# Image and text embedding, transformer block and routed mixture of experts

A Trainium2 kernel in raw Bass, and a series of changes to it. Each change is traced through the code, then its result is given.

The kernel runs batches of 384 tokens through gray-scale edge features, text embeddings, 16-head attention, a shared feed-forward part and then a mixture of experts over all tokens. Each engine has its own instruction program, and only semaphores order the engines; `Signal.at(batch, n)` turns a batch and a step into a semaphore count. In every batch the body goes through 24 steps in which TensorE fills three rotating PSUM banks, and ScalarE and VectorE empty them into SBUF. After the last batch, Pool gathers the rows of each expert tile and scatters the results into `out` with an accumulating DMA, using two buffers that alternate by tile parity. Buffers such as `rest`, `smax` and `slot_i` are reused in every group or tile, so each reuse has to stand behind the last reader.

## The inputs

The reference program's inputs, by name, type and shape:

~~~text
x: float32 [8, 3, 256, 256]
x_txt: int32 [8, 128]
L0_tok_scharr: float32 [2, 1, 3, 3]
L0_txt_base_weight: float32 [256, 8000]
L0_txt_lora_A: float32 [8000, 16]
L0_txt_lora_B: float32 [16, 256]
L0_attn_w_qkv: float32 [768, 256]
L0_attn_w_out: float32 [256, 256]
L0_ffn_router_DE: float32 [256, 8]
L0_ffn_w1_eDF: float32 [8, 256, 704]
L0_ffn_w3_eDF: float32 [8, 256, 704]
L0_ffn_w2_eFD: float32 [8, 704, 256]
L0_ffn_ws1_DF: float32 [256, 704]
L0_ffn_ws3_DF: float32 [256, 704]
L0_ffn_ws2_FD: float32 [704, 256]
~~~

## The kernel

This version passes the check below. Parts that the changes do not touch are left out, as marked.

~~~python
from contextlib import ExitStack
import concourse.bass as bass
from concourse import mybir
ALU = mybir.AluOpType
ACT = mybir.ActivationFunctionType
AX = mybir.AxisListType
F32 = mybir.dt.float32
F32R = mybir.dt.float32r
BF16 = mybir.dt.bfloat16
I32 = mybir.dt.int32
P = 128
EPS = 1e-5
GRAY = (0.2989, 0.587, 0.114)
USES = [
    (0, "attn_back", 3, -1), (0, "shift", 1, 0),
    (1, "xT", 0, 1), (1, "xT", 1, 1),
    (2, "attnT", 0, -1), (2, "attnT", 1, -1),
    (3, "qk", 0, 1), (4, "qk", 2, 1), (5, "qk", 1, 1), (5, "qk", 3, 1),
    (6, "shift", 2, 0), (6, "proj", 0, -1), (7, "proj", 1, -1), (7, "proj", 2, -1),
    (8, "attn_back", 0, 0),
    (9, "x2T", 0, -1), (9, "x2T", 1, -1),
    (10, "router", 0, -1),
# ... lines 23 to 35 left out
BANK = {(what, n): i % 3 for i, (_, what, n, _) in enumerate(USES)}
PROLOGUE = [("loraT", 0), ("loraT", 1), ("lora", 0), ("lora", 1), ("lora", 2), ("lora", 3),
# ... lines 38 to 41 left out
PLACE = {("qk", 0): 0, ("qk", 2): 1, ("qk", 1): 2, ("qk", 3): 3}
HALVES = 24
class Signal:
    def __init__(self, sem, per, by=1):
        self.sem, self.per, self.by = sem, per, by
    def at(self, batch, n=None):
        return (batch * self.per + (self.per if n is None else n + 1)) * self.by
def embed_block_moe_kernel(nc, x, x_txt, scharr, base_rows, lora_A, lora_B, w_qkvT, w_outT, router,
                           w1, w3, w2, ws1, ws3, ws2, out):
    NB, C, IMG, D = x.shape
    TXT = x_txt.shape[1]
    TOK = IMG + TXT
    NT = TOK // P
    HEADS = 16
    DH = D // HEADS
    VOCAB, RANK = lora_A.shape
    E, _, F = w1.shape
    NF = (F + P - 1) // P
    FT = [min(P, F - P * f) for f in range(NF)]
    DC = D // P
    G = 4
    NG = HEADS // G
    NTOK = NB * TOK
    COLS = NB * NT
    TILES = NTOK // P + E - 1
    HF = F // 2
    PARTS = [(0, 0), (0, 1), (0, 2), (1, 0), (1, 1), (2, 0)]
    KROWS = len(PARTS) * DH
    assert NT == 3 and DC == 2 and DH == 16 and KROWS + 3 <= P and HF <= 512 and HF % 2 == 0
    parts_dram = nc.dram_tensor("parts_dram", [3, 4, P, TOK], BF16).ap()
    shift_dram = nc.dram_tensor("shift_dram", [3, HEADS, TOK], BF16).ap()
    gated_dram = nc.dram_tensor("gated_dram", [NB, TOK, D], F32).ap()
    ctx = ExitStack()
    with ctx:
        def sb(name, shape, dt, scope=ctx):
            return scope.enter_context(nc.sbuf_tensor(name, shape, dt))
        def ps(name, shape, dt):
            return ctx.enter_context(nc.psum_tensor(name, shape, dt))
        def signal(name, per, by=1):
            return Signal(ctx.enter_context(nc.semaphore(name)), per, by)
        def sem(name):
            return ctx.enter_context(nc.semaphore(name))
# ... lines 84 to 102 left out
        def room(words):
            at[0] += words
            return arena[:, at[0] - words:at[0]]
# ... lines 106 to 175 left out
        KINDS = {"attn_back": 4, "shift": 4, "xT": 2, "attnT": 2, "qk": 4, "proj": 3, "x2T": 2,
# ... lines 177 to 240 left out
        rt_i = rest[:, 64:128].bitcast(I32)
        onehot = rest[:, 128:128 + COLS * E // 2].bitcast(BF16).rearrange("p (c e) -> p c e", c=COLS)
        tile_hot = attn[:, :, :].rearrange("p t d -> p (t d)")[:, 0:COLS * TILES].rearrange("p (c t) -> p c t", c=COLS)
        tile_val = mid_f[:, :, :].rearrange("p i t -> p (i t)")[:, 0:COLS * TILES].bitcast(BF16)\
            .rearrange("p (c i t) -> p c i t", c=COLS, i=2)
        slot_hot = xn[:, :, :].rearrange("p t d -> p (t d)").bitcast(BF16).rearrange("p (c s) -> p c s", c=12)
        slot_i = sb("slot_i", [P, 4], I32)
        minus_half = sb("minus_half", [P, NT], F32)
        gated_rows = gated_dram.rearrange("b t d -> (b t) d")
        out_rows = out.rearrange("b t d -> (b t) d")
        ids_in = sem("ids_in")
        taps_halved = sem("taps_halved")
        onehot_made = sem("onehot_made")
# ... lines 254 to 257 left out
        LOW_AT = {12 + f: f for f in range(NF)}
        def gray_rows(k):
            dy, dx = divmod(k, 3)
            return gray[:, dy:dy + 2, dx:dx + D]
        def uses_of(phase):
            if phase == "prologue":
                return [(None, what, n, 1) for what, n in PROLOGUE]
            front, back, core_ = phase != NB - 1 and phase != "end", phase != 0, phase != "end"
            return [u for u in USES if {1: front, 0: core_, -1: back}[u[3]]]
        def phase_before(phase):
            return {"prologue": None, 0: "prologue", "loop": "loop", NB - 2: "loop",
                    NB - 1: NB - 2, "end": NB - 1}[phase]
        def wait_bank(pe, phase, j, what, n):
# ... lines 271 to 284 left out
            batch = 0 if kind in ("lora", "loraT") else j - back + ahead
            pe.wait_ge(taken[kind].sem, taken[kind].at(batch, PLACE.get((kind, m), m)))
        def bank(what, n):
            return work[:, BANK[what, n], :]
        def head_rows(g):
            return g // 2, (g % 2) * G * DH
        block = ctx.enter_context(nc.Block())
        @block.sync
        def _(sp):
# ... lines 294 to 301 left out
            def load_halo(b):
                if isinstance(b, int) and b == 0:
                    sp.wait_ge(picture0_step, 3)
                else:
                    sp.wait_ge(product_added.sem, product_added.at(b - 1, 1))
                sp.dma_start(gray[1:P, 0, 1:D + 1], gray[0:P - 1, 2, 1:D + 1]).then_inc(halo_in.sem, 16)
                sp.dma_start(gray[0:P - 1, 3, 1:D + 1], gray[1:P, 1, 1:D + 1]).then_inc(halo_in.sem, 16)
            def write_parts(b):
# ... lines 310 to 312 left out
                for m in (0, 2, 1, 3):
                    sp.wait_ge(parts_made.sem, parts_made.at(b, PLACE["qk", m]))
                    sp.dma_start(parts_dram[:, m].rearrange("a p t -> p a t"), parts[:, :, m, :]
                                 ).then_inc(parts_out.sem, 16)
            def load_stack(b, g):
                sp.wait_ge(parts_out.sem, parts_out.at(b))
                sp.sem_inc(sp_passed, 1)
                if not (isinstance(b, int) and b == 0):
                    sp.wait_ge(st_made.sem, st_made.at(b - 1, 12 * g + 11))
                m, row = head_rows(g)
                for i, (pq, pk) in enumerate(PARTS):
                    for dst, part, tile in ((q_st, pq, m), (k_st, pk, 2 + m)):
                        sp.dma_start(dst[DH * i:DH * i + DH, G * g:G * g + G, :],
                                     parts_dram[part, tile, row:row + G * DH, :]
                                     .rearrange("(h d) t -> d h t", d=DH)).then_inc(stack_in[g].sem, 16)
            def move_shift(b, g):
                sp.wait_ge(taken["shift"].sem, taken["shift"].at(b, g))
                sp.dma_start(shift_dram[:, G * g:G * g + G, :], shift_T[:, :]).then_inc(shift_out.sem, 16)
                sp.wait_ge(shift_out.sem, shift_out.at(b, g))
                for a in range(3):
                    sp.dma_start(q_st[KROWS + a:KROWS + a + 1, G * g:G * g + G, :],
                                 shift_dram[a:a + 1, G * g:G * g + G, :]).then_inc(shift_in[g].sem, 16)
            def store_rows(dram, picture, text, b, done):
                pic = dram[bass.ds(b, 1), 0:IMG, :].rearrange("a (p r) d -> p (a r) d", r=2)
                sp.dma_start(pic, picture).then_inc(done.sem, 16)
                txt = dram[bass.ds(b, 1), IMG:TOK, :].rearrange("a p d -> p (a d)")
                sp.dma_start(txt, text).then_inc(done.sem, 16)
            def store_gated(b):
                sp.wait_ge(gated_made.sem, gated_made.at(b))
                store_rows(gated_dram, xn2[:, 0:2, :], xn2[:, 2, :], b, gated_out)
            def store_out(b):
                sp.wait_ge(taken["down"].sem, taken["down"].at(b))
                store_rows(out, h[:, bass.ds(b * NT, 2), :], h[:, bass.ds(b * NT + 2, 1), :].rearrange("p a d -> p (a d)"),
                           b, rows_out)
            def load_weight(i, dst, src):
                sp.dma_start(dst, src).then_inc(weights_in[i], 16)
            load_x(0)
            with nc.allow_non_contiguous_dma(reason="1024 token numbers"):
                sp.dma_start(ids[:, :], x_txt.rearrange("b t -> t b")).then_inc(ids_in, 16)
            sp.dma_start(lora_b, lora_B).then_inc(small_in, 16)
            sp.dma_start(taps[:, :, :].rearrange("p f k -> p (f k)"),
# ... lines 354 to 407 left out
            def load_expert(e):
                sl = e % 3
                sp.dma_start(wx[0][:, sl], w1[e].rearrange("(c p) n -> p c n", p=P)).then_inc(expert_in[e % 2], 16)
                sp.dma_start(wx[1][:, sl], w3[e].rearrange("(c p) n -> p c n", p=P)).then_inc(expert_in[e % 2], 16)
                sp.dma_start(wx[2][:, sl, 0:NF - 1], w2[e, 0:(NF - 1) * P, :].rearrange("(c p) n -> p c n", p=P)
                             ).then_inc(expert_in[e % 2], 16)
                sp.dma_start(wx[2][0:FT[-1], sl, NF - 1], w2[e, (NF - 1) * P:F, :]).then_inc(expert_in[e % 2], 16)
# ... lines 415 to 433 left out
        def _(pool):
            made_n = [0]
            def const(ins):
                made_n[0] += 1
                ins.then_inc(consts_made, 1)
            const(nc.gpsimd.memset(gray[:, :, :], 0.0))
            const(nc.gpsimd.memset(ident[:, :], 0.0))
            const(nc.gpsimd.memset(identb[:, :], 0.0))
            const(nc.gpsimd.memset(onesb[:, :], 1.0))
            pool.wait_ge(consts_made, made_n[0])
            const(nc.gpsimd.memset(k_st[KROWS:KROWS + 3], 1.0))
            pool.wait_ge(consts_made, made_n[0])
            const(nc.gpsimd.memset(v_sb, 1.0))
            const(nc.gpsimd.memset(minus_half[:, :], -0.5))
            pool.wait_ge(consts_made, made_n[0])
            const(nc.gpsimd.affine_select(out=ident[:, :], in_=ident[:, :], compare_op=ALU.not_equal, fill=1.0,
                                          base=0, pattern=[[-1, P]], channel_multiplier=1))
            const(nc.gpsimd.affine_select(out=identb[:, :], in_=identb[:, :], compare_op=ALU.not_equal, fill=1.0,
# ... lines 452 to 454 left out
            def add_product(b, n):
                pool.wait_ge(product_made.sem, product_made.at(b - 1, n))
                if not (isinstance(b, int) and b == 1 and n == 0):
                    pool.wait_ge(product_added.sem, product_added.at(b - 1, n - 1))
                into = gray[:, 1:3, 1:D + 1] if n < 2 else edge[:, (n - 2) // 8]
                nc.gpsimd.tensor_tensor(into, into, product[:, n % 2], ALU.add).then_inc(product_added.sem, 1)
            def norm_scale(which, b):
                pool.wait_ge(ln_aggr[which].sem, ln_aggr[which].at(b))
                pool.sem_inc(pool_passed, 1)
                nc.gpsimd.tensor_scalar(rstd[:, which, :], mv[:, which, :, 1], EPS, None, ALU.add
                                        ).then_inc(ln_rstd[which].sem, 1)
                pool.wait_ge(ln_rstd[which].sem, ln_rstd[which].at(b, 0))
                nc.gpsimd.tensor_tensor(rstd[:, which, :], rstd[:, which, :], minus_half[:, :], ALU.pow
                                        ).then_inc(ln_rstd[which].sem, 1)
            def low_mid(b, f):
                n = FT[f]
                pool.wait_ge(mid_high.sem, mid_high.at(b, f))
                nc.gpsimd.tensor_tensor(mid[1][0:n, f, :], mid_f[0:n, f % 2, :], mid[0][0:n, f, :].bitcast(F32),
                                        ALU.subtract).then_inc(mid_low.sem, 1)
            pool.wait_ge(ids_step, 3)
            for b in range(NB):
                nc.gpsimd.indirect_dma_start(h[:, NT * b + 2, :], None, base_rows[:, :],
                                             bass.IndirectOffsetOnAxis(ids[:, b:b + 1], 0)).then_inc(text_in, 16)
                nc.gpsimd.indirect_dma_start(lora_a[:, b, :], None, lora_A[:, :],
                                             bass.IndirectOffsetOnAxis(ids[:, b:b + 1], 0)).then_inc(lora_in, 16)
            norm_scale(0, 0)
            for n in range(18):
# ... lines 482 to 486 left out
            const(nc.gpsimd.memset(lower_e[:, :, :], 1.0))
            pool.wait_ge(consts_made, made_n[0])
            const(nc.gpsimd.affine_select(out=lower_e[:, :, :], in_=lower_e[:, :, :], compare_op=ALU.is_gt, fill=0.0,
                                          base=0, pattern=[[1, E], [-1, E]], channel_multiplier=0))
# ... lines 491 to 516 left out
            def gather(k, i):
                nc.gpsimd.indirect_dma_start(xg[:, i, :], None, gated_rows,
                                             bass.IndirectOffsetOnAxis(slot_i[:, i:i + 1], 0),
                                             bounds_check=NTOK - 1, oob_is_err=False).then_inc(row_in[i], 16)
            def pick_slots(k, i, n):
                nc.gpsimd.tensor_copy(slot_i[:, i:i + 1], slot_of[:, bass.ds(k, 1)]).then_inc(slot_picked, 1)
                pool.wait_ge(slot_picked, n)
                pool.sem_inc(pool_passed, 1)
            def scatter(k, i, n):
                if not (isinstance(k, int) and k < 2):
                    pool.wait_ge(row_out[i], (k - i) * 8)
                pick_slots(k, 2 + i, n)
                pool.wait_ge(e_y, k + 1)
                pool.sem_inc(pool_passed, 1)
                nc.gpsimd.indirect_dma_start(out_rows, bass.IndirectOffsetOnAxis(slot_i[:, 2 + i:3 + i], 0), y_e[:, i, :],
                                             None, bounds_check=NTOK - 1, oob_is_err=False, compute_op=ALU.add
                                             ).then_inc(row_out[i], 16)
            nc.gpsimd.memset(xg, 0.0).then_inc(row_cleared, 1)
            pool.wait_ge(row_cleared, 1)
            pool.wait_ge(routed, 1)
            pool.wait_ge(gated_out.sem, gated_out.at(NB - 1))
            pool.wait_ge(rows_out.sem, rows_out.at(NB - 1))
            for i in range(2):
                pick_slots(i, i, i + 1)
                gather(i, i)
            def turn(k, i, last):
                if not last:
                    pool.wait_ge(e_xT, k + 1)
                    pick_slots(k + 2, i, 2 * k + 3)
                    gather(k + 2, i)
                    scatter(k, i, 2 * k + 4)
                else:
                    scatter(k, i, TILES + k + 1)
            turn(0, 0, False)
            turn(1, 1, False)
            with pool.Fori(2, TILES - 3, 2) as k:
                turn(k, 0, False)
                turn(k + 1, 1, False)
            turn(TILES - 3, 0, False)
            turn(TILES - 2, 1, True)
            turn(TILES - 1, 0, True)
            pool.wait_ge(row_out[0], 16 * (TILES // 2 + 1))
            pool.wait_ge(row_out[1], 16 * (TILES // 2))
        @block.scalar
        def _(act):
            def begin_gray(b):
                act.wait_ge(x_loaded.sem, x_loaded.at(b))
                if isinstance(b, int) and b == 1:
                    act.wait_ge(picture0_step, PICTURE0)
                nc.scalar.activation(gray[:, 1:3, 1:D + 1], x_in[:, 0], ACT.Copy, scale=GRAY[0]
                                     ).then_inc(gray_begun.sem, 1)
# ... lines 568 to 592 left out
            def copy_high(kind, n, b, dst):
                act.wait_ge(made[kind].sem, made[kind].at(b, n))
                nc.scalar.activation(dst[0][:, n, :], bank(kind, n)[:, 0:TOK], ACT.Copy).then_inc(high[kind].sem, 1)
            def copy_ot(j, g):
                act.wait_ge(pv_made.sem, pv_made.at(j, 3 * g + 2))
                if not (isinstance(j, int) and j == 0 and g == 0):
                    act.wait_ge(made["attn_back"].sem, made["attn_back"].at(j, g - 1))
                nc.scalar.activation(ot[:, :], pv_ps[:, 0:TOK], ACT.Copy).then_inc(ot_copied.sem, 1)
            def copy_shift(b, g):
                act.wait_ge(made["shift"].sem, made["shift"].at(b, g))
                if not (isinstance(b, int) and b == 0 and g == 0):
                    act.wait_ge(shift_out.sem, shift_out.at(b, g - 1))
                nc.scalar.activation(shift_T[:, :], bank("shift", g).bitcast(BF16)[0:3 * G, 0:TOK], ACT.Copy
                                     ).then_inc(taken["shift"].sem, 1)
            def part1(b, m):
                n = PLACE["qk", m]
                act.wait_ge(made["qk"].sem, made["qk"].at(b, n))
                if not (isinstance(b, int) and b == 0):
                    act.wait_ge(parts_out.sem, parts_out.at(b - 1))
                nc.scalar.activation(parts[:, 0, m, :], bank("qk", m)[:, 0:TOK], ACT.Copy).then_inc(high["qk"].sem, 1)
            def copy_v(b, t):
                act.wait_ge(made["v"].sem, made["v"].at(b, t))
                if not (isinstance(b, int) and b == 0):
                    act.wait_ge(pv_made.sem, pv_made.at(b - 1))
                nc.scalar.activation(v_sb[:, t, :, 0:DH], bank("v", t)[:, 0:D].rearrange("p (h d) -> p h d", h=HEADS),
                                     ACT.Copy).then_inc(taken["v"].sem, 1)
            def tanh_of(b, f):
                act.wait_ge(made["gate"].sem, made["gate"].at(b, f))
                act.wait_ge(taken["gate"].sem, taken["gate"].at(b, f - 2) if f >= 2 else taken["gate"].at(b - 1))
                n = FT[f]
                nc.scalar.activation(tanh[0:n, f % 2, :], bank("gate", f)[0:n, 0:TOK], ACT.Tanh, scale=0.5
                                     ).then_inc(tanh_made.sem, 1)
            def high_mid(b, f):
                act.wait_ge(taken["up"].sem, taken["up"].at(b, f))
                if not (isinstance(b, int) and b == 0):
                    act.wait_ge(made["down"].sem, made["down"].at(b - 1))
                n = FT[f]
                nc.scalar.activation(mid[0][0:n, f, :], mid_f[0:n, f % 2, :], ACT.Copy).then_inc(mid_high.sem, 1)
            def gate_exponential(b):
                act.wait_ge(best_found.sem, best_found.at(b))
                if not (isinstance(b, int) and b == 0):
                    act.wait_ge(gated_made.sem, gated_made.at(b - 1))
                nc.scalar.activation(gate[:, :], best[:, :], ACT.Exp, scale=-1.0).then_inc(gate_exp.sem, 1)
            act.wait_ge(taps_halved, 1)
            for n in range(2):
                act.wait_ge(made["loraT"].sem, n + 1)
                nc.scalar.activation(lora_aT[:, 4 * P * n:4 * P * n + 4 * P], bank("loraT", n)[0:RANK, :], ACT.Copy
                                     ).then_inc(taken["loraT"].sem, 1)
            begin_gray(1)
            for n in range(2):
# ... lines 643 to 650 left out
            copy_shift(0, 0)
            act.wait_ge(consts_made, CORE_CONSTS)
            for t in range(NT):
                copy_v(0, t)
            act.wait_ge(w_split, SPLITS)
            def body(j, front, back, conv, end=False):
                f, b, c = j + 1, j - 1, j + 2
                for q in range(HALVES):
# ... lines 659 to 670 left out
                    for at_q, what, n, ahead in USES:
# ... lines 672 to 677 left out
                        elif what == "attnT":
                            if n == 0 and not (isinstance(b, int) and b == 0):
                                act.wait_ge(made["up"].sem, made["up"].at(b - 1))
                            copy_high("attnT", n, b, attnT)
                        elif what == "x2T":
# ... lines 683 to 706 left out
            def e_transposed(k):
                act.wait_ge(e_xT, k + 1)
                if not (isinstance(k, int) and k == 0):
                    act.wait_ge(e_up, k)
                nc.scalar.activation(xT_e, pv_ps[:, 0:D], ACT.Copy).then_inc(e_xT_copied, 1)
            def e_gate(k):
                act.wait_ge(e_up, k + 1)
                if not (isinstance(k, int) and k == 0):
                    act.wait_ge(e_u, k)
                nc.scalar.activation(tanh_e, st_ps[:, :, 0:HF], ACT.Tanh, scale=0.5).then_inc(e_tanh, 1)
            def e_mid_transposed(k):
                act.wait_ge(e_midT, k + 1)
                if not (isinstance(k, int) and k == 0):
                    act.wait_ge(e_down, k)
                nc.scalar.activation(midT_e[:, 0:4 * P], work[:, 0, :], ACT.Copy).then_inc(e_midT_a, 1)
            def e_result(k, i):
                act.wait_ge(e_down, k + 1)
                if not (isinstance(k, int) and k < 2):
                    act.wait_ge(row_out[i], (k - i) * 8)
                nc.scalar.activation(y_e[:, i, :], work[:, 2, 0:D], ACT.Copy).then_inc(e_y, 1)
            e_transposed(0)
            e_gate(0)
            e_transposed(1)
            def two_tiles(k):
                for i in (1, 0):
                    kk = k + 1 - i
                    e_gate(kk)
                    e_transposed(kk + 1)
                    e_mid_transposed(kk - 1)
                    e_result(kk - 1, 1 - i)
            two_tiles(1)
            with act.Fori(3, TILES - 2, 2) as k:
                two_tiles(k)
            for kk in (TILES - 2, TILES - 1):
                e_gate(kk)
                if kk < TILES - 1:
                    e_transposed(kk + 1)
                e_mid_transposed(kk - 1)
                e_result(kk - 1, (kk - 1) % 2)
# ... lines 746 to 748 left out
        def _(dve):
            V = nc.vector
            dve.wait_ge(ids_in, 16)
            V.tensor_scalar(ids_n[:, :], ids[:, :], 0, VOCAB, ALU.is_lt, ALU.mult).then_inc(ids_step, 1)
            dve.wait_ge(ids_step, 1)
            V.tensor_tensor(ids_n[:, :], ids_n[:, :], ids[:, :], ALU.add).then_inc(ids_step, 1)
            dve.wait_ge(ids_step, 2)
            V.tensor_scalar(ids[:, :], ids_n[:, :], VOCAB - 1, 0, ALU.min, ALU.max).then_inc(ids_step, 1)
            splits = [0]
            def split(dst, src, loaded, count):
                dve.wait_ge(weights_in[loaded], count)
                splits[0] += 1
                V.tensor_copy(dst[0], src).then_inc(w_high, 1)
                dve.wait_ge(w_high, splits[0])
                V.tensor_tensor(dst[1], src, dst[0].bitcast(F32), ALU.subtract).then_inc(w_split, 1)
            def as3(room_, c):
                return room_.rearrange("p (c n) -> p c n", c=c)
            def edges(b):
                for f in range(2):
# ... lines 768 to 770 left out
                        dve.wait_ge(product_added.sem, product_added.at(b - 1, 9 + 8 * f))
                    V.scalar_tensor_tensor(out=edge[:, f], in0=edge[:, f], scalar=-1.0, in1=edge[:, f],
                                           op0=ALU.mult, op1=ALU.max).then_inc(edge_step.sem, 1)
                dve.wait_ge(edge_step.sem, edge_step.at(b, 1))
                V.tensor_tensor(h[:, bass.ds(b * NT, 2), :], edge[:, 0], edge[:, 1], ALU.add).then_inc(edge_step.sem, 1)
            def norm_stats(which, b):
                if not (isinstance(b, int) and b == 0):
                    dve.wait_ge(ln_done[which].sem, ln_done[which].at(b - 1))
                dve.sem_inc(dve_passed, 1)
                for t in range(NT):
                    V.bn_stats(stats[:, which, t, :], h[:, bass.ds(b * NT + t, 1), :].rearrange("p a d -> p (a d)")
                               ).then_inc(ln_stats[which].sem, 1)
                for t in range(NT):
                    dve.wait_ge(ln_stats[which].sem, ln_stats[which].at(b, t))
                    dve.sem_inc(dve_passed, 1)
                    V.bn_aggr(mv[:, which, t, :], stats[:, which, t, :]).then_inc(ln_aggr[which].sem, 1)
            def norm_apply(which, b, dst):
                dve.wait_ge(ln_rstd[which].sem, ln_rstd[which].at(b))
                for t in range(NT):
                    V.tensor_scalar(dst[:, t, :], h[:, bass.ds(b * NT + t, 1), :].rearrange("p a d -> p (a d)"),
                                    mv[:, which, t, 0:1], rstd[:, which, t:t + 1], ALU.subtract, ALU.mult
                                    ).then_inc(ln_done[which].sem, 1)
            def low_part(kind, n, b, dst):
                dve.wait_ge(high[kind].sem, high[kind].at(b, n))
                V.tensor_tensor(dst[1][:, n, :], bank(kind, n)[:, 0:TOK], dst[0][:, n, :].bitcast(F32), ALU.subtract
                                ).then_inc(taken[kind].sem, 1)
            def parts23(b, m):
                n = PLACE["qk", m]
                dve.wait_ge(high["qk"].sem, high["qk"].at(b, n))
                if not (isinstance(b, int) and b == 0 and n == 0):
                    dve.wait_ge(parts_made.sem, parts_made.at(b, n - 1))
                V.tensor_tensor(rest[:, :], bank("qk", m)[:, 0:TOK], parts[:, 0, m, :], ALU.subtract
                                ).then_inc(taken["qk"].sem, 1)
                dve.wait_ge(taken["qk"].sem, taken["qk"].at(b, n))
                V.tensor_copy(parts[:, 1, m, :], rest[:, :]).then_inc(part2_made.sem, 1)
                dve.wait_ge(part2_made.sem, part2_made.at(b, n))
                V.tensor_tensor(parts[:, 2, m, :], rest[:, :], parts[:, 1, m, :], ALU.subtract
                                ).then_inc(parts_made.sem, 1)
            def maxima(b, g, i):
                hh, t = divmod(i, NT)
                n = 12 * g + i
                if i == 0 and not (isinstance(b, int) and b == 0 and g == 0):
                    dve.wait_ge(shift_split.sem, shift_split.at(b, g - 1))
                dve.wait_ge(smax_made.sem, smax_made.at(b, n))
                V.reduce_max(smax[:, t, hh:hh + 1], sm_ps[:, n % 2, 0:TOK], axis=AX.X).then_inc(smax_found.sem, 1)
            def split_shift(b, g):
                dve.wait_ge(smax_found.sem, smax_found.at(b, 12 * g + 11))
                if not (isinstance(b, int) and b == 0 and g == 0):
                    dve.wait_ge(made["shift"].sem, made["shift"].at(b, g - 1))
                V.tensor_scalar(shift_p[:, :, 0, :], smax[:, :, :], -1.0, None, ALU.mult).then_inc(shift_step.sem, 1)
                dve.wait_ge(shift_step.sem, shift_step.at(b, 3 * g))
                V.scalar_tensor_tensor(out=smax_r[:, :, :], in0=smax[:, :, :], scalar=-1.0, in1=shift_p[:, :, 0, :],
                                       op0=ALU.mult, op1=ALU.subtract).then_inc(shift_step.sem, 1)
                dve.wait_ge(shift_step.sem, shift_step.at(b, 3 * g + 1))
                V.tensor_copy(shift_p[:, :, 1, :], smax_r[:, :, :]).then_inc(shift_step.sem, 1)
                dve.wait_ge(shift_step.sem, shift_step.at(b, 3 * g + 2))
                V.tensor_tensor(shift_p[:, :, 2, :], smax_r[:, :, :], shift_p[:, :, 1, :], ALU.subtract
                                ).then_inc(shift_split.sem, 1)
            def normalise(j, g):
                dve.wait_ge(made["attn_back"].sem, made["attn_back"].at(j, g))
                if not (isinstance(j, int) and j == 0 and g == 0):
                    dve.wait_ge(taken["attn_back"].sem, taken["attn_back"].at(j, g - 1))
                rows = bank("attn_back", g)[:, 0:NT * P].rearrange("p (t h d) -> p t h d", t=NT, h=G)
                V.reciprocal(rden[:, :, :], rows[:, :, :, DH]).then_inc(rden_made.sem, 1)
                dve.wait_ge(rden_made.sem, rden_made.at(j, g))
                V.tensor_tensor(attn[:, :, G * DH * g:G * DH * (g + 1)].rearrange("p t (h d) -> p t h d", h=G),
                                rows[:, :, :, 0:DH], rden[:, :, :].unsqueeze(3).to_broadcast([P, NT, G, DH]), ALU.mult
                                ).then_inc(taken["attn_back"].sem, 1)
            def add_to_rows(kind, b, t):
                dve.wait_ge(made[kind].sem, made[kind].at(b, t))
                row = h[:, bass.ds(b * NT + t, 1), :].rearrange("p a d -> p (a d)")
                V.tensor_tensor(row, bank(kind, t)[:, 0:D], row, ALU.add).then_inc(taken[kind].sem, 1)
            def take_scores(b):
                dve.wait_ge(made["router"].sem, made["router"].at(b))
                V.tensor_copy(scores8[:, bass.ds(b * NT, NT), :],
                              bank("router", 0)[:, 0:NT * E].rearrange("p (t e) -> p t e", t=NT)
                              ).then_inc(taken["router"].sem, 1)
                dve.wait_ge(taken["router"].sem, taken["router"].at(b))
                dve.sem_inc(dve_passed, 1)
                V.reduce_max(best[:, :], scores8[:, bass.ds(b * NT, NT), :], axis=AX.X).then_inc(best_found.sem, 1)
            def gate_rows(b):
                dve.wait_ge(gate_exp.sem, gate_exp.at(b))
                V.tensor_scalar(gate[:, :], gate[:, :], 1.0, None, ALU.add).then_inc(gate_step.sem, 1)
                dve.wait_ge(gate_step.sem, gate_step.at(b, 0))
                V.reciprocal(gate[:, :], gate[:, :]).then_inc(gate_step.sem, 1)
                dve.wait_ge(gate_step.sem, gate_step.at(b, 1))
                for t in range(NT):
                    V.tensor_scalar(xn2[:, t, :], xn2[:, t, :], gate[:, t:t + 1], None, ALU.mult
                                    ).then_inc(gated_made.sem, 1)
            def middle(b, f):
                n = FT[f]
                dve.wait_ge(tanh_made.sem, tanh_made.at(b, f))
                if not (isinstance(b, int) and b == 0 and f == 0):
                    dve.wait_ge(taken["up"].sem, taken["up"].at(b, f - 1))
                V.scalar_tensor_tensor(out=half_u[0:n, :], in0=tanh[0:n, f % 2, :], scalar=1.0,
                                       in1=bank("gate", f)[0:n, 0:TOK], op0=ALU.add, op1=ALU.mult
                                       ).then_inc(taken["gate"].sem, 1)
                dve.wait_ge(taken["gate"].sem, taken["gate"].at(b, f))
                dve.wait_ge(made["up"].sem, made["up"].at(b, f))
                dve.wait_ge(mid_low.sem, mid_low.at(b, f - 2) if f >= 2 else mid_low.at(b - 1))
                V.scalar_tensor_tensor(out=mid_f[0:n, f % 2, :], in0=half_u[0:n, :], scalar=0.5,
                                       in1=bank("up", f)[0:n, 0:TOK], op0=ALU.mult, op1=ALU.mult
                                       ).then_inc(taken["up"].sem, 1)
            pic_n = [0]
            def pic_step(ins):
                pic_n[0] += 1
                ins.then_inc(picture0_step, 1)
                dve.wait_ge(picture0_step, pic_n[0])
            dve.wait_ge(small_in, 32)
            V.tensor_scalar(taps[:, :, :], taps[:, :, :], 0.5, None, ALU.mult).then_inc(taps_halved, 1)
            dve.wait_ge(taps_halved, 1)
            dve.wait_ge(consts_made, CORE_CONSTS)
            dve.wait_ge(x_loaded.sem, x_loaded.at(0))
            middle_rows = gray[:, 1:3, 1:D + 1]
# ... lines 885 to 903 left out
            for n in range(4):
                dve.wait_ge(made["lora"].sem, n + 1)
                rows = h[:, 2 * NT * n + 2:2 * NT * n + 6:3, :]
                V.tensor_tensor(rows, bank("lora", n).rearrange("p (b d) -> p b d", b=2), rows, ALU.add
                                ).then_inc(taken["lora"].sem, 1)
            dve.wait_ge(edge_step.sem, edge_step.at(0))
            dve.wait_ge(taken["lora"].sem, 4)
            norm_stats(0, 0)
            norm_apply(0, 0, xn)
# ... lines 913 to 928 left out
            norm_apply(0, 1, xn)
            def body(j, front, back, conv, end=False):
                f, b, c = j + 1, j - 1, j + 2
                for q in range(HALVES):
# ... lines 933 to 961 left out
                    if q == 7 and back:
                        dve.wait_ge(taken["proj"].sem, taken["proj"].at(b))
                        norm_stats(1, b)
                    if q == 8 and back:
# ... lines 966 to 980 left out
            def step(ins):
                n_route[0] += 1
                ins.then_inc(route_step, 1)
                dve.wait_ge(route_step, n_route[0])
            dve.wait_ge(consts_made, CONSTS)
            top = rt_small[:, 0:COLS]
            step(V.reduce_max(top, scores8[:, :, :], axis=AX.X))
# ... lines 988 to 1008 left out
            step(V.tensor_tensor(rt_b[:, 64:64 + TILES], expert, three, ALU.add))
            step(V.tensor_scalar(three, expert, 6.0, -3.0, ALU.is_ge, ALU.mult))
            step(V.tensor_tensor(rt_b[:, 64:64 + TILES], rt_b[:, 64:64 + TILES], three, ALU.add))
            step(V.tensor_scalar(rt_b[:, 64:64 + TILES], rt_b[:, 64:64 + TILES], 1.0, None, ALU.mult))
            step(V.tensor_copy(route_i[0:1, 0:TILES], rt_b[0:1, 0:TILES]))
            step(V.tensor_copy(route_i[0:1, TILES:2 * TILES], rt_b[0:1, 64:64 + TILES]))
            step(V.tensor_scalar(route_i[0:1, 2 * TILES:2 * TILES + E], base[0:1, :], 1.0, None, ALU.max))
            step(V.scalar_tensor_tensor(out=rt_a, in0=base.unsqueeze(1).to_broadcast([P, COLS, E]), scalar=float(P),
                                        in1=work[:, 0, 0:COLS * E].rearrange("p (c e) -> p c e", c=COLS),
                                        op0=ALU.mult, op1=ALU.add))
            step(V.tensor_tensor(rt_a, rt_a, onehot, ALU.mult))
            step(V.tensor_reduce(top, rt_a, axis=AX.X, op=ALU.add))
            step(V.tensor_copy(rt_i[:, 0:COLS], top))
# ... lines 1022 to 1044 left out
            step(V.scalar_tensor_tensor(out=rt_b[:, 32:32 + TILES], in0=work[:, 2, 0:TILES], scalar=64.0,
                                        in1=rt_b[:, 0:TILES], op0=ALU.mult, op1=ALU.add))
            V.tensor_scalar(slot_of[:, :], rt_b[:, 32:32 + TILES], float(NTOK), None, ALU.add).then_inc(routed, 1)
            def e_middle(k):
                dve.wait_ge(e_tanh, k + 1)
# ... lines 1050 to 1056 left out
            def e_mid_transposed(k):
                dve.wait_ge(e_midT, k + 1)
                if not (isinstance(k, int) and k == 0):
                    dve.wait_ge(e_down, k)
                V.tensor_copy(midT_e[:, 4 * P:5 * P], work[:, 1, 0:P]).then_inc(e_midT_b, 1)
                V.tensor_copy(midT_e[0:FT[-1], 5 * P:6 * P], work[0:FT[-1], 1, P:2 * P]).then_inc(e_midT_b, 1)
# ... lines 1063 to 1068 left out
        def _(pe):
            MM = nc.tensor.matmul
            def three_passes(out_, pairs):
                terms = [(a[i], b[k]) for a, b in pairs for i, k in ((0, 0), (0, 1), (1, 0))]
                for n, (a, b) in enumerate(terms):
                    last = MM(out_, a, b, start=(n == 0), stop=(n == len(terms) - 1))
                return last
            def transposes(phase, j, kind, n, b, src, c):
                wait_bank(pe, phase, j, kind, n)
                for t in range(NT):
                    last = nc.tensor.transpose(bank(kind, n)[:, t * P:(t + 1) * P], src[:, t, c * P:(c + 1) * P],
                                               ident[:, :])
                last.then_inc(made[kind].sem, 1)
            def project_qk(phase, j, b, m):
                wait_bank(pe, phase, j, "qk", m)
                pe.wait_ge(taken["xT"].sem, taken["xT"].at(b))
                three_passes(bank("qk", m)[:, 0:TOK],
                             [([w[:, c, m * P:(m + 1) * P] for w in wqkv], [a[:, c, :] for a in xT]) for c in range(DC)]
                             ).then_inc(made["qk"].sem, 1)
            def project_v(phase, j, b, t):
                wait_bank(pe, phase, j, "v", t)
                three_passes(bank("v", t)[:, 0:D],
                             [([a[:, c, t * P:(t + 1) * P] for a in xT], [w[:, c, 2 * D:3 * D] for w in wqkv])
                              for c in range(DC)]).then_inc(made["v"].sem, 1)
# ... lines 1093 to 1101 left out
            def transpose_shift(phase, j, b, g):
                wait_bank(pe, phase, j, "shift", g)
                pe.wait_ge(shift_split.sem, shift_split.at(b, g))
                dst = bank("shift", g).bitcast(BF16)
                for t in range(NT):
# ... lines 1107 to 1119 left out
            def weigh_values(j, step):
                g, kc = divmod(step, NT)
                if step == 0:
                    pe.wait_ge(taken["v"].sem, taken["v"].at(j))
                if kc == 0 and not (isinstance(j, int) and j == 0 and g == 0):
                    pe.wait_ge(ot_copied.sem, ot_copied.at(j, g - 1))
# ... lines 1126 to 1130 left out
            def transpose_back(phase, j, b, g):
                wait_bank(pe, phase, j, "attn_back", g)
                pe.wait_ge(ot_copied.sem, ot_copied.at(b, g))
                for t in range(NT):
                    last = nc.tensor.transpose(bank("attn_back", g)[:, t * P:(t + 1) * P], ot[:, t * P:(t + 1) * P],
                                               ident[:, :])
                last.then_inc(made["attn_back"].sem, 1)
            def project_out(phase, j, b, t):
                wait_bank(pe, phase, j, "proj", t)
                pe.wait_ge(taken["attnT"].sem, taken["attnT"].at(b))
                three_passes(bank("proj", t)[:, 0:D],
                             [([a[:, c, t * P:(t + 1) * P] for a in attnT], [w[:, c, :] for w in wo])
                              for c in range(DC)]).then_inc(made["proj"].sem, 1)
            def router_scores(phase, j, b):
                wait_bank(pe, phase, j, "router", 0)
                pe.wait_ge(taken["x2T"].sem, taken["x2T"].at(b))
                for t in range(NT):
                    last = three_passes(bank("router", 0)[:, t * E:(t + 1) * E],
# ... lines 1149 to 1151 left out
            def shared_up(phase, j, b, f, kind, w):
                wait_bank(pe, phase, j, kind, f)
                three_passes(bank(kind, f)[0:FT[f], 0:TOK],
                             [([a[:, c, f * P:f * P + FT[f]] for a in w], [a[:, c, :] for a in x2T])
                              for c in range(DC)]).then_inc(made[kind].sem, 1)
            def shared_down(phase, j, b, t):
                wait_bank(pe, phase, j, "down", t)
                pe.wait_ge(mid_low.sem, mid_low.at(b))
                three_passes(bank("down", t)[:, 0:D],
                             [([a[0:FT[f], f, t * P:(t + 1) * P] for a in mid], [w[0:FT[f], f, :] for w in wd])
                              for f in range(NF)]).then_inc(made["down"].sem, 1)
# ... lines 1163 to 1320 left out
def kernel(**inputs):
# ... lines 1322 to 1335 left out
    for name, a in laid.items():
        a = _np.ascontiguousarray(a)
        arrays[f"in_{name}_dram"] = a
        args.append(nc.dram_tensor(f"in_{name}_dram", a.shape, _mybir.dt.from_np(a.dtype), kind="ExternalInput").ap())
    shape = (t["x"].shape[0], t["x"].shape[2] + t["x_txt"].shape[1], t["x"].shape[3])
    args.append(nc.dram_tensor("out_0_dram", shape, _mybir.dt.float32, kind="ExternalOutput").ap())
# ... lines 1342 to 1345 left out
~~~

## The check

Each version is built for the chip and then run in the instruction-level simulator with its race detector on. The run must end, and the outputs must be finite and agree with the reference within bounds. A version can fail by a data race (a PSUM bank conflict among them), a semaphore race, a deadlock, NaN or inf, wrong values, a read of memory that it has not written, or a refusal by the build. The simulator fills memory that was never written with NaN and refuses most reads of bytes that still belong to an earlier tile.

## Change 1, to the kernel above

~~~diff
--- before.py
+++ after.py
@@ -244,7 +244,7 @@
         tile_val = mid_f[:, :, :].rearrange("p i t -> p (i t)")[:, 0:COLS * TILES].bitcast(BF16)\
             .rearrange("p (c i t) -> p c i t", c=COLS, i=2)
         slot_hot = xn[:, :, :].rearrange("p t d -> p (t d)").bitcast(BF16).rearrange("p (c s) -> p c s", c=12)
-        slot_i = sb("slot_i", [P, 4], I32)
+        slot_i = sb("slot_i", [P, 2], I32)
         minus_half = sb("minus_half", [P, NT], F32)
         gated_rows = gated_dram.rearrange("b t d -> (b t) d")
         out_rows = out.rearrange("b t d -> (b t) d")
@@ -523,12 +523,9 @@
                 pool.wait_ge(slot_picked, n)
                 pool.sem_inc(pool_passed, 1)
             def scatter(k, i, n):
-                if not (isinstance(k, int) and k < 2):
-                    pool.wait_ge(row_out[i], (k - i) * 8)
-                pick_slots(k, 2 + i, n)
-                pool.wait_ge(e_y, k + 1)
+                pool.wait_ge(e_y, n)
                 pool.sem_inc(pool_passed, 1)
-                nc.gpsimd.indirect_dma_start(out_rows, bass.IndirectOffsetOnAxis(slot_i[:, 2 + i:3 + i], 0), y_e[:, i, :],
+                nc.gpsimd.indirect_dma_start(out_rows, bass.IndirectOffsetOnAxis(slot_i[:, i:i + 1], 0), y_e[:, i, :],
                                              None, bounds_check=NTOK - 1, oob_is_err=False, compute_op=ALU.add
                                              ).then_inc(row_out[i], 16)
             nc.gpsimd.memset(xg, 0.0).then_inc(row_cleared, 1)
@@ -540,16 +537,13 @@
                 pick_slots(i, i, i + 1)
                 gather(i, i)
             def turn(k, i, last):
+                scatter(k, i, k + 1)
                 if not last:
                     pool.wait_ge(e_xT, k + 1)
-                    pick_slots(k + 2, i, 2 * k + 3)
+                    pool.wait_ge(row_out[i], (k - i) * 8 + 16)
+                    pick_slots(k + 2, i, k + 3)
                     gather(k + 2, i)
-                    scatter(k, i, 2 * k + 4)
-                else:
-                    scatter(k, i, TILES + k + 1)
-            turn(0, 0, False)
-            turn(1, 1, False)
-            with pool.Fori(2, TILES - 3, 2) as k:
+            with pool.Fori(0, TILES - 3, 2) as k:
                 turn(k, 0, False)
                 turn(k + 1, 1, False)
             turn(TILES - 3, 0, False)
@@ -727,16 +721,13 @@
             e_transposed(0)
             e_gate(0)
             e_transposed(1)
-            def two_tiles(k):
+            with act.Fori(1, TILES - 2, 2) as k:
                 for i in (1, 0):
                     kk = k + 1 - i
                     e_gate(kk)
                     e_transposed(kk + 1)
                     e_mid_transposed(kk - 1)
                     e_result(kk - 1, 1 - i)
-            two_tiles(1)
-            with act.Fori(3, TILES - 2, 2) as k:
-                two_tiles(k)
             for kk in (TILES - 2, TILES - 1):
                 e_gate(kk)
                 if kk < TILES - 1:
@@ -774,8 +765,6 @@
                 dve.wait_ge(edge_step.sem, edge_step.at(b, 1))
                 V.tensor_tensor(h[:, bass.ds(b * NT, 2), :], edge[:, 0], edge[:, 1], ALU.add).then_inc(edge_step.sem, 1)
             def norm_stats(which, b):
-                if not (isinstance(b, int) and b == 0):
-                    dve.wait_ge(ln_done[which].sem, ln_done[which].at(b - 1))
                 dve.sem_inc(dve_passed, 1)
                 for t in range(NT):
                     V.bn_stats(stats[:, which, t, :], h[:, bass.ds(b * NT + t, 1), :].rearrange("p a d -> p (a d)")
@@ -797,8 +786,6 @@
             def parts23(b, m):
                 n = PLACE["qk", m]
                 dve.wait_ge(high["qk"].sem, high["qk"].at(b, n))
-                if not (isinstance(b, int) and b == 0 and n == 0):
-                    dve.wait_ge(parts_made.sem, parts_made.at(b, n - 1))
                 V.tensor_tensor(rest[:, :], bank("qk", m)[:, 0:TOK], parts[:, 0, m, :], ALU.subtract
                                 ).then_inc(taken["qk"].sem, 1)
                 dve.wait_ge(taken["qk"].sem, taken["qk"].at(b, n))
@@ -809,8 +796,6 @@
             def maxima(b, g, i):
                 hh, t = divmod(i, NT)
                 n = 12 * g + i
-                if i == 0 and not (isinstance(b, int) and b == 0 and g == 0):
-                    dve.wait_ge(shift_split.sem, shift_split.at(b, g - 1))
                 dve.wait_ge(smax_made.sem, smax_made.at(b, n))
                 V.reduce_max(smax[:, t, hh:hh + 1], sm_ps[:, n % 2, 0:TOK], axis=AX.X).then_inc(smax_found.sem, 1)
             def split_shift(b, g):
@@ -828,8 +813,6 @@
                                 ).then_inc(shift_split.sem, 1)
             def normalise(j, g):
                 dve.wait_ge(made["attn_back"].sem, made["attn_back"].at(j, g))
-                if not (isinstance(j, int) and j == 0 and g == 0):
-                    dve.wait_ge(taken["attn_back"].sem, taken["attn_back"].at(j, g - 1))
                 rows = bank("attn_back", g)[:, 0:NT * P].rearrange("p (t h d) -> p t h d", t=NT, h=G)
                 V.reciprocal(rden[:, :, :], rows[:, :, :, DH]).then_inc(rden_made.sem, 1)
                 dve.wait_ge(rden_made.sem, rden_made.at(j, g))
@@ -860,8 +843,6 @@
             def middle(b, f):
                 n = FT[f]
                 dve.wait_ge(tanh_made.sem, tanh_made.at(b, f))
-                if not (isinstance(b, int) and b == 0 and f == 0):
-                    dve.wait_ge(taken["up"].sem, taken["up"].at(b, f - 1))
                 V.scalar_tensor_tensor(out=half_u[0:n, :], in0=tanh[0:n, f % 2, :], scalar=1.0,
                                        in1=bank("gate", f)[0:n, 0:TOK], op0=ALU.add, op1=ALU.mult
                                        ).then_inc(taken["gate"].sem, 1)
@@ -1012,7 +993,7 @@
             step(V.tensor_scalar(rt_b[:, 64:64 + TILES], rt_b[:, 64:64 + TILES], 1.0, None, ALU.mult))
             step(V.tensor_copy(route_i[0:1, 0:TILES], rt_b[0:1, 0:TILES]))
             step(V.tensor_copy(route_i[0:1, TILES:2 * TILES], rt_b[0:1, 64:64 + TILES]))
-            step(V.tensor_scalar(route_i[0:1, 2 * TILES:2 * TILES + E], base[0:1, :], 1.0, None, ALU.max))
+            step(V.tensor_copy(route_i[0:1, 2 * TILES:2 * TILES + E], base[0:1, :]))
             step(V.scalar_tensor_tensor(out=rt_a, in0=base.unsqueeze(1).to_broadcast([P, COLS, E]), scalar=float(P),
                                         in1=work[:, 0, 0:COLS * E].rearrange("p (c e) -> p c e", c=COLS),
                                         op0=ALU.mult, op1=ALU.add))
~~~

The change puts `scatter(k)` ahead of `gather(k + 2)` on two shared `slot_i` columns, folds peeled tiles into the loops, drops several VectorE waits, and copies `base` unclamped. Two things are to be checked: whether `e_y` can reach k + 1 before `gather(k + 2)` is issued, and whether `mv`, `rest`, `smax`, `rden` and `half_u` are overwritten only after their earlier readers.

In its first loop pass ScalarE runs `e_transposed(2)` ahead of `e_result(0)`. The former waits for `e_xT` at 3, which stands for tile 2, whose rows `gather(2)` brings. Pool now issues `scatter(0)`, waiting for `e_y` at 1, ahead of that gather, and `e_result(0)` raises `e_y` to 1. The circle closes, but Pool enters it only after `rows_out.at(NB - 1)`, when all batches are done.

Batch 0 meets the second place first. `split_shift` itself waits past its last read of `smax`. In `parts23` the first subtract writes `rest`, the copy reads it and raises `part2_made`, and the last subtract reads it and raises `parts_made`. For n = 0, VectorE waits for `part2_made` at 1 and issues that last subtract.

Ahead of its first subtract, the call for n = 1 waits only for `high["qk"]` at 2. `part1(0, 2)` raises that after `made["qk"]`, with no wait on `parts_made`. Its first subtract then overwrites `rest` while VectorE has waited only as far as the copy, so the last read of `rest` is unordered against this write.

Verdict: it fails with a data race.

Result: the version failed with a data race.

~~~text
RaceCondition: Single-core race (core 0)
WRITE(rest) without proper synchronization with prior op READ(rest) which is DVE instruction #52, but this WRITE is only synchronized with DVE instructions through #51.
Prior Instruction I-2720 : DVE TensorTensor wait:S[part2_made]>=1 out=[dt.bfloat16@arena_set+15360:[[29184, 128], [1, 384]]] in=[dt.float32@rest_set:[[384, 128], [1, 384]], dt.bfloat16@arena_set+13824:[[29184, 128], [1, 384]]] op=AluOpType.subtract  update:S[parts_made]++1
Current Instruction I-2722 : DVE TensorTensor wait:S[qk_high]>=2 out=[dt.float32@rest_set:[[384, 128], [1, 384]]] in=[dt.float32@work_set+512:[[1536, 128], [1, 384]], dt.bfloat16@arena_set+13056:[[29184, 128], [1, 384]]] op=AluOpType.subtract  update:S[qk_taken]++1
~~~

## Change 2, to the kernel above

~~~diff
--- before.py
+++ after.py
@@ -727,16 +727,13 @@
             e_transposed(0)
             e_gate(0)
             e_transposed(1)
-            def two_tiles(k):
+            with act.Fori(1, TILES - 2, 2) as k:
                 for i in (1, 0):
                     kk = k + 1 - i
                     e_gate(kk)
                     e_transposed(kk + 1)
                     e_mid_transposed(kk - 1)
                     e_result(kk - 1, 1 - i)
-            two_tiles(1)
-            with act.Fori(3, TILES - 2, 2) as k:
-                two_tiles(k)
             for kk in (TILES - 2, TILES - 1):
                 e_gate(kk)
                 if kk < TILES - 1:
@@ -774,8 +771,6 @@
                 dve.wait_ge(edge_step.sem, edge_step.at(b, 1))
                 V.tensor_tensor(h[:, bass.ds(b * NT, 2), :], edge[:, 0], edge[:, 1], ALU.add).then_inc(edge_step.sem, 1)
             def norm_stats(which, b):
-                if not (isinstance(b, int) and b == 0):
-                    dve.wait_ge(ln_done[which].sem, ln_done[which].at(b - 1))
                 dve.sem_inc(dve_passed, 1)
                 for t in range(NT):
                     V.bn_stats(stats[:, which, t, :], h[:, bass.ds(b * NT + t, 1), :].rearrange("p a d -> p (a d)")
@@ -797,8 +792,6 @@
             def parts23(b, m):
                 n = PLACE["qk", m]
                 dve.wait_ge(high["qk"].sem, high["qk"].at(b, n))
-                if not (isinstance(b, int) and b == 0 and n == 0):
-                    dve.wait_ge(parts_made.sem, parts_made.at(b, n - 1))
                 V.tensor_tensor(rest[:, :], bank("qk", m)[:, 0:TOK], parts[:, 0, m, :], ALU.subtract
                                 ).then_inc(taken["qk"].sem, 1)
                 dve.wait_ge(taken["qk"].sem, taken["qk"].at(b, n))
~~~

The change folds the peeled `two_tiles(1)` into the `act.Fori` loop and removes the `ln_done` wait from `norm_stats` and the `parts_made` wait from `parts23`. Two things are to be checked: whether `stats`, `mv` and `rest` are overwritten only after the previous call's readers are done with them, and whether the loop's first pass waits on counts of `e_down` and `row_out` that are right for tile 0.

`bn_aggr` reads `stats` and raises `ln_aggr`; `norm_scale` waits for all three increments, and `norm_apply` waits for the `ln_rstd` that results. A later `bn_stats` therefore follows those reads. A later `bn_aggr` waits for `ln_stats` from a `bn_stats` queued behind `norm_apply`, which covers `mv`.

`rest` has no such cover. For n = 0, `parts23` writes `rest`, copies it, waits for `part2_made` at 1, and issues the last subtract, which reads `rest` and raises `parts_made`. In the call for n = 1 the only wait ahead of the next write is `high["qk"]` at 2, raised by `part1(0, 2)`. That call waits for `made["qk"]`, and for b = 0 it skips its wait on `parts_out`. VectorE has thus waited for its own work only up to the copy when it issues the new `rest`.

In the loop's first pass `e_mid_transposed(0)` waits for `e_down` at 0, and `e_result(0, 0)` and `e_result(1, 1)` wait for `row_out` at 0, so that place holds. The write of `rest` stays unordered against its last reader in batch 0.

Verdict: it fails with a data race.

Result: the version failed with a data race.

~~~text
RaceCondition: Single-core race (core 0)
WRITE(rest) without proper synchronization with prior op READ(rest) which is DVE instruction #52, but this WRITE is only synchronized with DVE instructions through #51.
Prior Instruction I-2783 : DVE TensorTensor wait:S[part2_made]>=1 out=[dt.bfloat16@arena_set+15360:[[29184, 128], [1, 384]]] in=[dt.float32@rest_set:[[384, 128], [1, 384]], dt.bfloat16@arena_set+13824:[[29184, 128], [1, 384]]] op=AluOpType.subtract  update:S[parts_made]++1
Current Instruction I-2785 : DVE TensorTensor wait:S[qk_high]>=2 out=[dt.float32@rest_set:[[384, 128], [1, 384]]] in=[dt.float32@work_set+512:[[1536, 128], [1, 384]], dt.bfloat16@arena_set+13056:[[29184, 128], [1, 384]]] op=AluOpType.subtract  update:S[qk_taken]++1
~~~

## Change 3, to the kernel above

~~~diff
--- before.py
+++ after.py
@@ -523,8 +523,7 @@
                 pool.wait_ge(slot_picked, n)
                 pool.sem_inc(pool_passed, 1)
             def scatter(k, i, n):
-                if not (isinstance(k, int) and k < 2):
-                    pool.wait_ge(row_out[i], (k - i) * 8)
+                pool.wait_ge(row_out[i], (k - i) * 8)
                 pick_slots(k, 2 + i, n)
                 pool.wait_ge(e_y, k + 1)
                 pool.sem_inc(pool_passed, 1)
~~~

The change makes `scatter` wait on `row_out[i]` for every tile, including the first two, which skipped that wait before. Two things are to be checked: whether the count `(k - i) * 8` is valid and already met at `turn(0, 0, False)` and `turn(1, 1, False)`, and whether for later tiles it still covers the scatter that last read `slot_i[:, 2 + i]`.

`turn(0, 0, False)` calls `scatter` with k = 0 and i = 0, and `turn(1, 1, False)` with k = 1 and i = 1. The counts are (0 - 0) * 8 and (1 - 1) * 8, so both are 0. A semaphore value is never below 0, so `pool.wait_ge(row_out[i], 0)` passes at once, and `pick_slots`, the wait on `e_y` and the scatter follow in the same order as without it.

For later tiles k is 2m + i, and (k - i) * 8 is 16m. `pick_slots(k, 2 + i, n)` overwrites `slot_i[:, 2 + i]`, which the scatter of tile k - 2 read as its row offsets. By then exactly m scatters of that parity have been issued, each adding 16 to `row_out[i]`. The Trainium skill's DMA page says that only the full 16 means that a DMA's data has landed. With 16m in all, the count 16m is reached only when all m are complete, tile k - 2 included. Column `2 + i` is free when it is rewritten.

Verdict: it passes the check.

Result: the version passed the check.

## Change 4, to the kernel above

~~~diff
--- before.py
+++ after.py
@@ -809,8 +809,6 @@
             def maxima(b, g, i):
                 hh, t = divmod(i, NT)
                 n = 12 * g + i
-                if i == 0 and not (isinstance(b, int) and b == 0 and g == 0):
-                    dve.wait_ge(shift_split.sem, shift_split.at(b, g - 1))
                 dve.wait_ge(smax_made.sem, smax_made.at(b, n))
                 V.reduce_max(smax[:, t, hh:hh + 1], sm_ps[:, n % 2, 0:TOK], axis=AX.X).then_inc(smax_found.sem, 1)
             def split_shift(b, g):
~~~

The change removes from `maxima` the wait on `shift_split` for the previous group. Two things are to be checked: whether the first `V.reduce_max` of a group writes `smax` only after the previous group's `split_shift` has read it, and whether `split_shift`'s writes to `shift_p` and `smax_r` remain ordered behind the previous group's readers.

`split_shift` reads `smax` twice: in its `V.tensor_scalar`, which raises `shift_step` to `at(b, 3 * g)`, and in its `V.scalar_tensor_tensor`, which raises it to `at(b, 3 * g + 1)`. Ahead of `V.tensor_copy`, VectorE itself waits for `at(b, 3 * g + 1)`, so both reads are complete before `split_shift` ends. The removed wait was for `shift_split`, which `split_shift` raises on VectorE, so that call already stands earlier in the same program. The next group's first `V.reduce_max` is issued behind it and finds `smax` free.

The last readers of `shift_p` and `smax_r` are the closing `V.tensor_tensor` and the transposes on TensorE. The next `split_shift` still waits for `made["shift"].at(b, g - 1)`, which is 4b + g. `transpose_shift` for that group begins only after `shift_split.at(b, g - 1)`, the increment of the closing `V.tensor_tensor`, so the one wait covers both readers. For g = 0 in a later batch the count is 4b, all four groups of the batch before. Both buffers are rewritten only behind these readers.

Verdict: it passes the check.

Result: the version passed the check.
